# A change to a kernel

A Trainium2 kernel in raw Bass. Each change is traced through the code before it is run; then its result is given, and at the end why.

## The inputs

From the reference program:

~~~python
kernel_name = 'mk_perceiver_d1_seqx_r4_0f7a23'
~~~

The reference program's inputs, by name, type and shape:

~~~text
x: float32 [8, 64, 256]
ctx_1024: float32 [8, 1601, 256]
mask_BxSxS2_bf0: bool [8, 64, 1601]
L0_xattn_Wq: float32 [256, 256]
L0_xattn_bq: float32 [256]
L0_xattn_Wk: float32 [256, 256]
L0_xattn_bk: float32 [256]
L0_xattn_Wv: float32 [256, 256]
L0_xattn_bv: float32 [256]
L0_xattn_Wo: float32 [256, 256]
L0_xattn_bo: float32 [256]
L0_attn_Wq: float32 [16, 16, 256]
L0_attn_bq: float32 [16, 16]
L0_attn_Wk: float32 [16, 16, 256]
L0_attn_bk: float32 [16, 16]
L0_attn_Wv: float32 [16, 16, 256]
L0_attn_bv: float32 [16, 16]
L0_attn_Wo: float32 [256, 256]
L0_attn_bo: float32 [256]
L0_ffn_W_r: float32 [256, 256]
L0_ffn_W_k: float32 [256, 256]
L0_ffn_W_v: float32 [256, 256]
L0_ffn_mu_r: float32 [256]
L0_ffn_mu_k: float32 [256]
~~~

## The kernel

This version passes the check below. Parts that the changes do not touch are left out, as marked.

~~~python
import concourse.bass as bass
from concourse import mybir
from contextlib import ExitStack
# ... lines 4 to 9 stand in the diff
AX = mybir.AxisListType
P = 128
C_ID, C_PAIR, C_HEAD, C_SIDE = 0, 128, 160, 168
CONSTS = 176
class Ring:
    def __init__(self, banks, filled, freed, per_batch=0):
        self.banks, self.filled, self.freed = banks, filled, freed
        self.n, self.turns = len(banks), per_batch // len(banks)
    def bank(self, u):
        return self.banks[u % self.n]
    def count(self, u, batch):
        return batch * self.turns + u // self.n if self.turns else u // self.n
    def wait_free(self, eng, u, batch=0):
        if u >= self.n:
            eng.wait_ge(self.freed[u % self.n], self.count(u, batch))
    def wait_filled(self, eng, u, batch=0):
        eng.wait_ge(self.filled[u % self.n], self.count(u, batch) + 1)
    def last_fills(self, us):
        last = {}
        for u in us:
            last[u % self.n] = u
        return [(n, u // self.n + 1) for n, u in last.items()]
    def wait_taken(self, eng, us, batch=0):
        for n, count in self.last_fills(us):
            eng.wait_ge(self.freed[n], batch * self.turns + count if self.turns else count)
# ... lines 35 to 37 left out
):
    B, LQ, D = x.shape
    LK = ctx.shape[1]
    H = 16
    DK = D // H
    DH = D // P
    G = H // 2
    PAIR = 2 * DK
    KT = -(-LK // P)
    KTAIL = LK - (KT - 1) * P
    KPAD = KT * P
    CH = 402
    NCH = 4
    KS = NCH * CH
    T = B * LQ
    TJ = T // P
    LAST = B - 1
    QSCALE = -1.0 / DK ** 0.5
# ... lines 56 to 61 stand in the diff
    NK = DH * NCH
    SIDE = [
        [("V", 0), ("V", 1), ("V", 2)],
# ... lines 65 to 70 left out
        [],
# ... lines 72 to 78 stand in the diff
            order += [("PT", g, f) for f in range(len(PT_TILES))] + side[g]
        return {item: n for n, item in enumerate(order)}
    USE, USE_LAST = uses(SIDE), uses(SIDE_LAST)
    PER = len(USE)
# ... lines 83 to 88 stand in the diff
        def sem(name):
            return stack.enter_context(nc.semaphore(name))
        context = sb("context", [P, KT, D], F32)
# ... lines 92 to 105 left out
        wo = sb("wo", [P, DH, D], F32)
        attnT = sb("attnT", [P, DH, T], F32)
        xres = sb("xres", [P, TJ, D], F32)
# ... lines 109 to 115 left out
        pair_recip = sb("pair_recip", [P, 4, PAIR], F32)
        recipT = sb("recipT", [P, P], F32)
        prod = sb("prod", [P, 2, LQ], F32)
# ... lines 119 to 124 stand in the diff
        ident = cst[:, C_ID:C_ID + P]
        pair_mask = cst[:, C_PAIR:C_PAIR + PAIR]
        head_mask = cst[:, C_HEAD:C_HEAD + H // DH]
        side_mask = cst[:, C_SIDE:C_SIDE + 2]
        flat_pT = probsT[:, :, :, :].rearrange("p a b c -> p (a b c)")
        flat_p = probs[:, :, :].rearrange("p a b -> p (a b)")
        flat_v = values[:, :, :].rearrange("p a b -> p (a b)")
        flat_c = context[:, :, :].rearrange("p a b -> p (a b)")
        flat_k = keysT[:, :, :, :].rearrange("p a b c -> p (a b c)")
        def part(flat, at, *shape):
            size = 1
            for s in shape:
                size *= s
            v = flat[:, at:at + size]
            if len(shape) == 2:
                return v.rearrange("p (a b) -> p a b", b=shape[1])
            if len(shape) == 3:
                return v.rearrange("p (a b c) -> p a b c", b=shape[1], c=shape[2])
            return v.rearrange("p (a b c d) -> p a b c d", b=shape[1], c=shape[2], d=shape[3])
        xn = part(flat_p, 0, TJ, D)
# ... lines 145 to 150 left out
        score_banks = stack.enter_context(nc.psum_tensor("score_banks", [P, NCH, 512], F32))
        ring_banks = [stack.enter_context(nc.psum_tensor(f"ring{n}", [P, 512], F32)) for n in range(3)]
        pv_bank = stack.enter_context(nc.psum_tensor("pv_bank", [P, 512], F32))
        q_dram = nc.dram_tensor("q_stacks", (B, 3 * PAIR, G, P), F32, kind="Internal").ap()
# ... lines 155 to 162 left out
        stacked = [sem(f"stacked{g}") for g in range(G)]
        tail_w_loaded = sem("tail_w_loaded")
        out_stored = sem("out_stored")
        dve_step = sem("dve_step")
# ... lines 167 to 174 stand in the diff
        mask_ready = sem("mask_ready")
        scores_ready = sem("scores_ready")
        masked_ready = sem("masked_ready")
        probs_ready = sem("probs_ready")
        recip_step = sem("recip_step")
        pair_recip_ready = sem("pair_recip_ready")
        pv_ready = sem("pv_ready")
# ... lines 182 to 228 stand in the diff
            sp.dma_start(xres[:, :, :], x.rearrange("(j b) q d -> (b q) j d", b=2)).then_inc(x_loaded, 16)
            sp.dma_start(cst[:, :], consts).then_inc(x_loaded, 16)
            def load_context(b):
                src = ctx[b] if type(b) is int else \
# ... lines 233 to 313 left out
            for g in range(G):
                sp.wait_ge(stacked[g], 48 * B)
            for n, w in enumerate((sWq, sWk, sWv, sWo, fWr, fWk, fWv)):
                w = w.rearrange("h d e -> (h d) e") if len(w.shape) == 3 else w
# ... lines 318 to 324 stand in the diff
        def _(pool):
            for n, v in enumerate((bq, bk)):
# ... lines 327 to 339 left out
            for n, v in enumerate((mu_r, mu_k)):
                pool.dma_start(mus[:, n, 0, :], v.rearrange("(t p) -> p t", p=P),
                               allow_slow_non_contiguous=True).then_inc(small_loaded, 16)
# ... lines 343 to 357 stand in the diff
                ring.wait_filled(act, u, b)
                src = ring.bank(u)[:, :].rearrange("p (t k) -> p t k", t=DH)[:, :, 0:width]
                copy(ctxT_hi[:, :, 2 * n * P:2 * n * P + width], src).then_inc(hi_ready, 1)
            def keys_hi(n, u, b, first=False):
# ... lines 362 to 366 left out
                nc.scalar.activation(keysT[:, 0, half, c * CH:(c + 1) * CH].bitcast(F32R), ring.bank(u)[:, 0:CH],
                                     ACT.Identity, bias=cols[:, 1, half:half + 1]).then_inc(hi_ready, 1)
            def exps(b, g):
                s = b * G + g
                act.wait_ge(masked_ready, s + 1)
# ... lines 372 to 378 stand in the diff
            act.wait_ge(small_loaded, SMALL)
# ... lines 380 to 384 left out
            def body(b, last):
                for g in range(G):
# ... lines 387 to 399 left out
                    for kind, n in (SIDE_LAST if last else SIDE)[g]:
# ... lines 401 to 403 left out
                        if kind == "W":
                            ring.wait_filled(act, u, b)
                            copy(wT(n)[:, :, :], ring.bank(u)[:, :].rearrange("p (t d) -> p t d", t=DH))\
# ... lines 407 to 440 stand in the diff
            def link(ins):
# ... lines 442 to 466 stand in the diff
                nc.vector.tensor_scalar(qT[:, half, :], ring.bank(u)[:, :], cols[:, 0, half:half + 1], QSCALE,
                                        ALU.add, ALU.mult).then_inc(ring.freed[u % 3], 1)
# ... lines 469 to 475 left out
            flat = [v.rearrange("p a b c d -> p (a b c d)") for v in (q_pair, q_pair_hi, q_pair_lo)]
# ... lines 477 to 521 left out
            def body(b, last):
                made = 0
                for g in range(G):
# ... lines 525 to 529 left out
                    for kind, n in (SIDE_LAST if last else SIDE)[g]:
                        u = use((kind, n), last)
                        if kind == "V":
                            ring.wait_filled(dve, u, b)
                            tiles = min(2, KT - 2 * n)
                            nc.vector.tensor_tensor(
                                values[:, 2 * n:2 * n + tiles, :],
                                ring.bank(u)[:, 0:tiles * D].rearrange("p (t d) -> p t d", d=D),
                                bv_row[:, 0:tiles, :], ALU.add).then_inc(ring.freed[u % 3], 1)
# ... lines 539 to 544 stand in the diff
                        nc.vector.reciprocal(precip[:, :], psums[:, g - 2:g + 2]).then_inc(recip_step, 1)
# ... lines 546 to 549 left out
                    if g % 4 == 3:
# ... lines 551 to 555 left out
                        at = b * LQ
                        dst = attnT[:, g // 4, at:at + LQ] if type(b) is int else attnT[:, g // 4, bass.ds(at, LQ)]
                        nc.vector.tensor_tensor(dst, prod[:, 0, :], prod[:, 1, :], ALU.add).then_inc(pv_free, 1)
# ... lines 559 to 654 stand in the diff
                for n, (a, c) in enumerate(terms):
                    last = nc.tensor.matmul(dst, a, c, start=(n == 0), stop=(n == len(terms) - 1))
                return last
            def context_transposes(n, u, b, wait):
# ... lines 659 to 661 left out
                bank = ring.bank(u)
# ... lines 663 to 677 left out
            def project_values(n, u, b):
                ring.wait_free(pe, u, b)
                for i, t in enumerate(range(2 * n, min(2 * n + 2, KT))):
                    ks = slice(t * P, (t + 1) * P)
                    last = three_passes(ring.bank(u)[:, i * D:(i + 1) * D],
# ... lines 683 to 688 stand in the diff
                if g % 4 == 0:
# ... lines 690 to 718 left out
            def body(b, last_batch):
                for g in range(G):
# ... lines 721 to 733 left out
                    for kind, n in (SIDE_LAST if last_batch else SIDE)[g]:
# ... lines 735 to 739 left out
                        elif kind == "W":
                            ring.wait_free(pe, u, b)
                            if n == 0:
                                pe.wait_ge(tail_w_loaded, 16 * NW)
                            for half in range(DH):
                                for t in range(DH):
                                    at = half * D + t * P
# ... lines 747 to 752 stand in the diff
                            project_keys(n, u, b, False)
                    if g % 4 == 3:
                        need = [use(("PT", i, f), last_batch) for i in range(g - 3, g + 1) for f in range(len(PT_TILES))]
# ... lines 756 to 759 left out
                        for t in range(KT):
                            for p in range(4):
                                ch = (g - 3 + p) * PAIR
                                last = nc.tensor.matmul(pv_bank[p * PAIR:(p + 1) * PAIR, 0:P],
                                                        values[:, t, ch:ch + PAIR], probsT[:, p, t, :],
                                                        start=(t == 0), stop=(t == KT - 1))
                        last.then_inc(pv_ready, 1)
# ... lines 767 to 861 stand in the diff
        "L0_attn_Wq", "L0_attn_bq", "L0_attn_Wk", "L0_attn_bk", "L0_attn_Wv", "L0_attn_bv",
# ... lines 863 to 872 left out
def kernel(**inputs):
# ... lines 874 to 879 left out
    for name in _INS:
        a = _np.ascontiguousarray(inputs[name])
        arrays[f"in_{name}_dram"] = a
        args.append(nc.dram_tensor(f"in_{name}_dram", a.shape, _mybir.dt.from_np(a.dtype), kind="ExternalInput").ap())
    a = shape_constants(_np)
    arrays["in_consts_dram"] = a
    args.append(nc.dram_tensor("in_consts_dram", a.shape, _mybir.dt.from_np(a.dtype), kind="ExternalInput").ap())
    args.append(nc.dram_tensor("out_0_dram", (8, 64, 256), _mybir.dt.float32, kind="ExternalOutput").ap())
# ... lines 888 to 890 left out
~~~

## The check

Each version is built for the chip and then run in the instruction-level simulator with its race detector on. The run must end, and the outputs must be finite and agree with the reference within bounds. A version can fail by a data race, a semaphore race, a deadlock, NaN or inf, wrong values, a read of memory that it has not written, or a refusal by the build. The simulator fills memory that was never written with NaN and refuses most reads of bytes that still belong to an earlier tile.

## Change 1, to the kernel above

~~~diff
--- before.py
+++ after.py
@@ -4,6 +4,7 @@
 F32 = mybir.dt.float32
 F32R = mybir.dt.float32r
 BF16 = mybir.dt.bfloat16
+I32 = mybir.dt.int32
 U8 = mybir.dt.uint8
 ALU = mybir.AluOpType
 ACT = mybir.ActivationFunctionType
@@ -56,6 +57,7 @@
     MASKED = 2.0 ** 60
     PADDED = 2.0 ** 100
     EPS = 1e-5
+    RSQRT_SEED = 0x5F3759DF
     assert T % P == 0 and KS >= LK and CH % 2 == 0 and 2 * LQ == P
     PT_TILES = [range(0, 4), range(4, 7), range(7, 10), range(10, 13)]
     NV = NC = (KT + 1) // 2
@@ -72,7 +74,8 @@
     ]
     NW = 7
     SIDE_LAST = [SIDE[0], SIDE[1], [("V", 6), ("W", 0), ("W", 1)], [("W", 2), ("W", 3)],
-                 [("W", 4), ("W", 5)], [("W", 6)], [], []]
+                 [("W", 4), ("W", 5)], [("W", 6), ("Y", 0), ("Y", 1)], [("Y", 2), ("X", 0), ("X", 1)], [("X", 2)]]
+    EARLY = TJ - 1
     def uses(side):
         order = []
         for g in range(G):
@@ -83,6 +86,12 @@
     FIRST = [("X", 0), ("X", 1), ("Q", 0), ("Q", 1)] + [("C", n) for n in range(NC)] + [("K", n) for n in range(NK)]
     FUSE = {item: n for n, item in enumerate(FIRST)}
     BASE = len(FIRST)
+    STAGES = ["Y", "X", "QK", "V", "S0", "S1", "T0", "T1", "O", "OT", "Y2", "X3", "F", "FV"]
+    SKEW = [0, 2, 4, 5]
+    TAIL = sorted(((n, j) for n in range(len(STAGES)) for j in range(TJ) if j >= EARLY or n >= 2),
+                  key=lambda nj: (nj[0] + SKEW[nj[1]], nj[1]))
+    TAIL = [(STAGES[n], j) for n, j in TAIL]
+    TUSE = {item: n for n, item in enumerate(TAIL)}
     with ExitStack() as stack:
         def sb(name, shape, dt):
             return stack.enter_context(nc.sbuf_tensor(name, shape, dt))
@@ -119,6 +128,8 @@
         stats = sb("stats", [P, TJ, 6], F32)
         mv = sb("mv", [P, TJ, 2], F32)
         rstd = sb("rstd", [P, TJ], F32)
+        newton = sb("newton", [P, 5, TJ], F32)
+        newton_bits = sb("newton_bits", [P, 1, TJ], I32)
         sbv_col = sb("sbv_col", [P, 3, DH], F32)
         sbo_row = sb("sbo_row", [P, D], F32)
         mus = sb("mus", [P, 2, 2, DH], F32)
@@ -167,8 +178,6 @@
         act_step = sem("act_step")
         pads_ready = sem("pads_ready")
         xn_ready = sem("xn_ready")
-        var_ready = sem("var_ready")
-        std_ready = sem("std_ready")
         q_pair_ready = sem("q_pair_ready")
         weights_ready = sem("weights_ready")
         hi_ready = sem("hi_ready")
@@ -182,47 +191,44 @@
         prod_ready = sem("prod_ready")
         pv_free = sem("pv_free")
         ring = Ring(ring_banks, [sem(f"filled{n}") for n in range(3)], [sem(f"freed{n}") for n in range(3)], PER)
-        tail_banks = [score_banks[:, n, :] for n in range(NCH)] + [r[:, :] for r in ring_banks]
-        tring = Ring(tail_banks, [sem(f"tfilled{n}") for n in range(7)], [sem(f"tfreed{n}") for n in range(7)])
+        tail_banks = [score_banks[:, n, :] for n in range(NCH)] + [r[:, :] for r in ring_banks] + [pv_bank[:, :]]
+        tring = Ring(tail_banks, [sem(f"tfilled{n}") for n in range(8)], [sem(f"tfreed{n}") for n in range(8)])
         assert PER % 3 == 0
         def use(item, last=False):
             return BASE + (USE_LAST if last else USE)[item]
-        TAIL = [("Y", j) for j in range(TJ)] + [("X2", 0), ("X2", 1)]
-        TAIL += [("Q2", 0), ("Q2", 1), ("K2", 0), ("K2", 1)] + [("V2", j) for j in range(TJ)]
-        for n in range(TJ * DH + 1):
-            if n < TJ * DH:
-                TAIL.append(("S2", n))
-            if n >= 1:
-                TAIL.append(("P2", n - 1))
-        TAIL += [("O2", 0), ("O2", 1)] + [("Y2", j) for j in range(TJ)] + [("X3", 0), ("X3", 1)]
-        TAIL += [("FK", 0), ("FK", 1)] + [("FR", j) for j in range(TJ)] + [("FV", j) for j in range(TJ)]
-        TUSE = {item: n for n, item in enumerate(TAIL)}
         w_nat = part(flat_k, 0, NW, DH, D)
         wT6 = part(flat_c, 0, 6, DH, D)
         wT1 = sb("wT1", [P, DH, D], F32)
         def wT(n):
             return wT6[:, n] if n < 6 else wT1
         W_Q, W_K, W_V, W_O, W_FR, W_FK, W_FV = range(NW)
-        xn2 = part(flat_p, 0, TJ, D)
-        xnT2 = part(flat_p, TJ * D, DH, T)
-        q2T = part(flat_v, 0, DH, T)
-        k2T = part(flat_v, DH * T, DH, T)
-        k2_diag = part(flat_pT, 0, 2, H // DH, LQ)
-        p2 = part(flat_pT, 1024, 2, H // DH, LQ)
-        p2T = part(flat_pT, 2048, TJ * DH, T)[:, :, :]
-        v2 = part(flat_k, 0, B, G, PAIR)
-        x3T = part(flat_p, TJ * D, DH, T)
-        xprev = part(flat_v, 0, DH, T)
-        xrT = part(flat_pT, 0, DH, T)
-        xkT = part(flat_pT, DH * T, DH, T)
-        kaT = part(flat_pT, 2 * DH * T, DH, T)
-        gate = part(flat_pT, 3 * DH * T, TJ, D)
-        shifted2_ready = sem("shifted2_ready")
-        exp2_ready = sem("exp2_ready")
+        HH = H // DH
+        VW = DK + 1
+        at_k = NW * DH * D
+        xn2 = part(flat_k, at_k, TJ, D)
+        xnT2 = part(flat_k, at_k + TJ * D, TJ, DH, P)
+        q2T = part(flat_k, 0, TJ, DH, P)
+        k2T = part(flat_k, TJ * DH * P, TJ, P)
+        xrT = part(flat_k, TJ * (DH + 1) * P, TJ, DH, P)
+        xkT = part(flat_k, TJ * (2 * DH + 1) * P, TJ, DH, P)
+        k2_diag = part(flat_pT, 0, 2 * DH * 2, HH, LQ)
+        p2T = part(flat_pT, 2 * DH * 2 * HH * LQ, 2 * DH, 4, P)
+        p2 = part(flat_p, 0, 2 * DH, HH, LQ)
+        v2 = part(flat_v, 0, TJ * 2, G, 2 * VW)
+        o2 = part(flat_v, TJ * 2 * G * 2 * VW, TJ, D)
+        kaT, gate = xnT2, xn2
+        xn2_ready = sem("xn2_ready")
+        q2_ready = sem("q2_ready")
         diag_ready = sem("diag_ready")
-        p2_ready = sem("p2_ready")
-        mixed_ready = sem("mixed_ready")
-        small2 = sb("small2", [P, 3, H // DH], F32)
+        ones_ready = sem("ones_ready")
+        p2_ready = [sem("p2_ready0"), sem("p2_ready1")]
+        xn3_ready = sem("xn3_ready")
+        scaled_ready = sem("scaled_ready")
+        relu_ready = sem("relu_ready")
+        ka_ready = sem("ka_ready")
+        sum_ready = sem("sum_ready")
+        small2 = sb("small2", [P, 2, HH], F32)
+        recip2 = sb("recip2", [P, H], F32)
         block = stack.enter_context(nc.Block())
         @block.sync
         def _(sp):
@@ -318,7 +324,7 @@
                 sp.dma_start(w_nat[:, n], w.rearrange("(t p) n -> p t n", p=P)).then_inc(tail_w_loaded, 16)
             out_t = out.rearrange("(j b) q d -> (b q) j d", b=2)
             for j in range(TJ):
-                tring.wait_taken(sp, [TUSE["FV", j]])
+                sp.wait_ge(sum_ready, j + 1)
                 sp.dma_start(out_t[:, j, :], xres[:, j, :]).then_inc(out_stored, 16)
             sp.wait_ge(out_stored, 16 * TJ)
         @block.gpsimd
@@ -343,15 +349,21 @@
             pool.memset(ctxT_hi[:, :, LK:KPAD].bitcast(F32), 0.0).then_inc(pads_ready, 1)
             pool.memset(ctxT_lo[:, :, LK:KPAD].bitcast(F32), 0.0).then_inc(pads_ready, 1)
             pool.memset(mask_add[:, LK:KS], PADDED).then_inc(pads_ready, 1)
+            for j in range(TJ):
+                pool.wait_ge(q2_ready, j + 1)
+                if j >= 2:
+                    tring.wait_filled(pool, TUSE["S1", j - 2])
+                for b2 in range(2):
+                    nc.gpsimd.tensor_tensor(
+                        k2_diag[:, (j % 2) * 4 + 2 + b2],
+                        k2T[:, j, b2 * LQ:(b2 + 1) * LQ].unsqueeze(1).broadcast_to([P, HH, LQ]),
+                        head_mask.unsqueeze(2).broadcast_to([P, HH, LQ]), ALU.mult).then_inc(diag_ready, 1)
         SMALL = 16 * 12
         PADS = 3
         @block.scalar
         def _(act):
             def copy(dst, src):
                 return nc.scalar.activation(dst, src, ACT.Copy)
-            def sqrt_of_variance(n):
-                act.wait_ge(var_ready, n)
-                nc.scalar.activation(rstd[:, :], rstd[:, :], ACT.Sqrt).then_inc(std_ready, 1)
             def context_hi(n, u, b):
                 tiles = min(2, KT - 2 * n)
                 width = P * tiles if n < NC - 1 else KTAIL
@@ -372,7 +384,6 @@
                 nc.scalar.activation(probs[:, g % 2, 0:KS], probs[:, g % 2, 0:KS], ACT.Exp,
                                      bias=xmin[:, g % 2:g % 2 + 1], scale=-1.0,
                                      accum_out=psums[:, g:g + 1]).then_inc(probs_ready, 1)
-            sqrt_of_variance(1)
             for n in range(2):
                 ring.wait_filled(act, FUSE["X", n])
                 copy(xnT[:, n, :], ring.bank(FUSE["X", n])[:, :]).then_inc(ring.freed[FUSE["X", n] % 3], 1)
@@ -407,34 +418,61 @@
                                 .then_inc(ring.freed[u % 3], 1)
                         if kind == "K":
                             keys_hi(n, u, b)
+                        if kind == "X":
+                            ring.wait_filled(act, u, b)
+                            nc.scalar.activation(xnT2[:, n].rearrange("p t c -> p (t c)"), ring.bank(u)[:, 0:D], ACT.Copy)\
+                                .then_inc(ring.freed[u % 3], 1)
             with act.Fori(0, LAST) as b:
                 body(b, False)
             body(LAST, True)
-            def take(item, dst, src=None, func=ACT.Copy, **more):
-                u = TUSE[item]
+            act.wait_ge(pv_free, 2 * B + 1)
+            for stage, j in TAIL:
+                u = TUSE[stage, j]
+                if stage in ("Y", "O", "Y2", "FV"):
+                    continue
                 tring.wait_filled(act, u)
-                nc.scalar.activation(dst, tring.bank(u)[:, :] if src is None else src(tring.bank(u)), func, **more)\
-                    .then_inc(tring.freed[u % tring.n], 1)
-            sqrt_of_variance(2)
-            for n in range(2):
-                take(("X2", n), xnT2[:, n, :])
-            for n in range(DH):
-                take(("Q2", n), q2T[:, n, :], func=ACT.Identity, bias=sbv_col[:, 0, n:n + 1])
-            for n in range(DH):
-                take(("K2", n), k2T[:, n, :], func=ACT.Identity, bias=sbv_col[:, 1, n:n + 1])
-            for n in range(TJ * DH):
-                act.wait_ge(shifted2_ready, n + 1)
-                nc.scalar.activation(p2[:, n % 2], p2[:, n % 2], ACT.Exp, scale=DK ** -0.5).then_inc(exp2_ready, 1)
-                if n >= 1:
-                    take(("P2", n - 1), p2T[:, n - 1])
-            take(("P2", TJ * DH - 1), p2T[:, TJ * DH - 1])
-            for n in range(DH):
-                take(("O2", n), attnT[:, n, :], func=ACT.Identity, bias=sbv_col[:, 2, n:n + 1])
-            sqrt_of_variance(3)
-            for n in range(2):
-                take(("X3", n), x3T[:, n, :])
-            for j in range(TJ):
-                take(("FR", j), gate[:, j, :], src=lambda k: k[:, 0:D], func=ACT.Sigmoid)
+                bank, freed = tring.bank(u), tring.freed[u % tring.n]
+                if stage == "X":
+                    copy(xnT2[:, j].rearrange("p t c -> p (t c)"), bank[:, 0:D]).then_inc(freed, 1)
+                elif stage == "QK":
+                    for half in range(DH):
+                        nc.scalar.activation(q2T[:, j, half], bank[:, half * P:(half + 1) * P],
+                                             ACT.Identity, bias=sbv_col[:, 0, half:half + 1])
+                    nc.scalar.activation(k2T[:, j], bank[:, 3 * P:4 * P], ACT.Identity, bias=sbv_col[:, 1, 1:2])\
+                        .then_inc(q2_ready, 1)
+                elif stage == "V":
+                    for h2 in range(2):
+                        last = nc.scalar.activation(
+                            v2[:, 2 * j:2 * j + 2, :, h2 * VW:h2 * VW + DK].rearrange("p b g d -> p (b g) d"),
+                            bank[:, :].rearrange("p (a h d) -> p a h d", h=2, d=DK)[:, :, h2, :],
+                            ACT.Identity, scale=pair_mask[:, h2 * DK:h2 * DK + 1])
+                    last.then_inc(freed, 1)
+                elif stage in ("S0", "S1"):
+                    half = int(stage[1])
+                    tring.wait_taken(act, [u])
+                    rows = p2[:, (j % 2) * 2 + half]
+                    nc.scalar.activation(rows, rows, ACT.Exp, scale=DK ** -0.5).then_inc(p2_ready[half], 1)
+                elif stage in ("T0", "T1"):
+                    if j >= 2:
+                        tring.wait_filled(act, TUSE["O", j - 2])
+                    copy(p2T[:, (j % 2) * 2 + int(stage[1])], bank[:, :].rearrange("p (g c) -> p g c", c=P))                        .then_inc(freed, 1)
+                elif stage == "OT":
+                    for half in range(DH):
+                        last = nc.scalar.activation(attnT[:, half, j * P:(j + 1) * P], bank[:, half * P:(half + 1) * P],
+                                                    ACT.Identity, bias=sbv_col[:, 2, half:half + 1])
+                    last.then_inc(freed, 1)
+                elif stage == "X3":
+                    for n, dst in ((0, xrT), (1, xkT)):
+                        for half in range(DH):
+                            last = nc.scalar.activation(dst[:, j, half], bank[:, half * P:(half + 1) * P],
+                                                        ACT.Copy, scale=mus[:, n, 0, half:half + 1])
+                    last.then_inc(scaled_ready, 1)
+                elif stage == "F":
+                    keys = kaT[:, j].rearrange("p t c -> p (t c)")
+                    nc.scalar.activation(keys, bank[:, 0:D], ACT.Relu).then_inc(relu_ready, 1)
+                    nc.scalar.activation(gate[:, j], bank[:, D:2 * D], ACT.Tanh, scale=0.5).then_inc(freed, 1)
+                    act.wait_ge(relu_ready, j + 1)
+                    nc.scalar.activation(keys, keys, ACT.Square).then_inc(ka_ready, 1)
         @block.vector
         def _(dve):
             steps = [0]
@@ -442,25 +480,44 @@
                 steps[0] += 1
                 ins.then_inc(dve_step, 1)
                 dve.wait_ge(dve_step, steps[0])
-            def layernorm(n, dst):
-                for j in range(TJ):
+            def layernorm(tiles, dst, ready):
+                j0, n = tiles[0], len(tiles)
+                for j in tiles:
                     last = nc.vector.bn_stats(stats[:, j, :], xres[:, j, :])
                 link(last)
-                for j in range(TJ):
+                for j in tiles:
                     last = nc.vector.bn_aggr(mv[:, j, :], stats[:, j, :])
                 link(last)
-                nc.vector.tensor_scalar(rstd[:, :], mv[:, :, 1], EPS, None, ALU.add).then_inc(var_ready, 1)
-                dve.wait_ge(std_ready, n)
-                link(nc.vector.reciprocal(rstd[:, :], rstd[:, :]))
-                for j in range(TJ):
+                v = [newton[:, i, 0:n] for i in range(3)]
+                y, t, bits = newton[:, 3, 0:n], newton[:, 4, 0:n], newton_bits[:, 0, 0:n]
+                link(nc.vector.tensor_scalar(v[0], mv[:, j0:j0 + n, 1], EPS, None, ALU.add))
+                nc.vector.tensor_scalar(v[1], v[0], 0.25, None, ALU.mult)
+                nc.vector.tensor_scalar(v[2], v[0], 0.0625, None, ALU.mult)
+                link(nc.vector.tensor_scalar(bits, v[0].bitcast(I32), 1, None, ALU.logical_shift_right))
+                link(nc.vector.tensor_scalar(y.bitcast(I32), bits, -1, RSQRT_SEED, ALU.mult, ALU.add))
+                for i in range(3):
+                    if n == 1:
+                        link(nc.vector.scalar_tensor_tensor(out=t, in0=y, scalar=v[i], in1=y, op0=ALU.mult, op1=ALU.mult))
+                    else:
+                        link(nc.vector.tensor_tensor(t, y, y, ALU.mult))
+                        link(nc.vector.tensor_tensor(t, t, v[i], ALU.mult))
+                    link(nc.vector.scalar_tensor_tensor(out=y, in0=t, scalar=-3.0, in1=y, op0=ALU.add, op1=ALU.mult))
+                link(nc.vector.tensor_scalar(rstd[:, j0:j0 + n], y, -0.125, None, ALU.mult))
+                for j in tiles:
                     nc.vector.tensor_scalar(dst[:, j, :], xres[:, j, :], mv[:, j, 0:1], rstd[:, j:j + 1],
-                                            ALU.subtract, ALU.mult).then_inc(xn_ready, 1)
+                                            ALU.subtract, ALU.mult).then_inc(ready, 1)
+            def output_projected(j, bank, freed, wait_sum):
+                nc.vector.tensor_tensor(xres[:, j, :], bank[:, 0:D], xres[:, j, :], ALU.add).then_inc(freed, 1)
+                wait_sum()
+                layernorm([j], xn2, xn2_ready)
+                nc.vector.tensor_tensor(xres[:, j, :], xres[:, j, :], sbo_row[:, :], ALU.add)
             dve.wait_ge(x_loaded, 32)
-            layernorm(1, xn)
+            layernorm(range(TJ), xn, xn_ready)
             dve.wait_ge(w_loaded, 48)
             link(nc.vector.tensor_copy(wk_hi[:, :, :], w_raw[:, 1]))
             nc.vector.tensor_tensor(wk_lo[:, :, :], w_raw[:, 1], wk_hi[:, :, :], ALU.subtract).then_inc(weights_ready, 1)
             dve.wait_ge(small_loaded, SMALL)
+            nc.vector.tensor_scalar(mus[:, :, 1, :], mus[:, :, 0, :], -1.0, 1.0, ALU.mult, ALU.add)
             for half in range(DH):
                 u = FUSE["Q", half]
                 ring.wait_filled(dve, u)
@@ -539,6 +596,11 @@
                         elif kind in "CK":
                             made += 1
                             (context_lo if kind == "C" else keys_lo)(n, u, b, (b + 1) * HI + made)
+                        elif kind == "Y":
+                            if n == 0:
+                                dve.wait_ge(tail_w_loaded, 16 * NW)
+                            ring.wait_filled(dve, u, b)
+                            output_projected(n, ring.bank(u), ring.freed[u % 3], lambda: ring.wait_taken(dve, [u], b))
                     if g % 4 == 2:
                         h = 2 * b + g // 4
                         dve.wait_ge(probs_ready, b * G + g + 2)
@@ -559,96 +621,74 @@
             with dve.Fori(0, LAST) as b:
                 body(b, False)
             body(LAST, True)
-            def bank_of(item):
-                u = TUSE[item]
+            ones = v2.rearrange("p b g (h d) -> p (b g) h d", h=2)[:, :, :, DK]
+            nc.vector.tensor_copy(ones, pair_mask.rearrange("p (h d) -> p h d", h=2)[:, :, 0].unsqueeze(1)
+                                  .broadcast_to([P, TJ * 2 * G, 2])).then_inc(ones_ready, 1)
+            for stage, j in TAIL:
+                if stage in ("X", "V", "T0", "T1", "OT", "F"):
+                    continue
+                u = TUSE[stage, j]
                 tring.wait_filled(dve, u)
-                return tring.bank(u), tring.freed[u % tring.n]
-            for j in range(TJ):
-                y, freed = bank_of(("Y", j))
-                nc.vector.tensor_tensor(xres[:, j, :], y[:, 0:D], xres[:, j, :], ALU.add).then_inc(freed, 1)
-            tring.wait_taken(dve, [TUSE["Y", j] for j in range(TJ)])
-            layernorm(2, xn2)
-            for j in range(TJ):
-                last = nc.vector.tensor_tensor(xres[:, j, :], xres[:, j, :], sbo_row[:, :], ALU.add)
-            link(last)
-            link(nc.vector.tensor_scalar(mus[:, :, 1, :], mus[:, :, 0, :], -1.0, 1.0, ALU.mult, ALU.add))
-            def diag(n):
-                j, half = divmod(n, DH)
-                for b2 in range(2):
-                    m = 2 * n + b2
-                    if m >= 2:
-                        tring.wait_filled(dve, TUSE["S2", (m - 2) // 2])
-                    at = (2 * j + b2) * LQ
-                    nc.vector.tensor_tensor(
-                        k2_diag[:, m % 2], k2T[:, half, at:at + LQ].unsqueeze(1).broadcast_to([P, H // DH, LQ]),
-                        head_mask.unsqueeze(2).broadcast_to([P, H // DH, LQ]), ALU.mult).then_inc(diag_ready, 1)
-            for j in range(TJ):
-                v, freed = bank_of(("V2", j))
-                for b2 in range(2):
-                    last = nc.vector.tensor_tensor(
-                        v2[:, 2 * j + b2], v[:, b2 * D:(b2 + 1) * D].rearrange("p (g c) -> p g c", c=PAIR),
-                        pair_mask.unsqueeze(1).broadcast_to([P, G, PAIR]), ALU.mult)
-                last.then_inc(freed, 1)
-            tring.wait_taken(dve, [TUSE["K2", 0], TUSE["K2", 1]])
-            diag(0)
-            def softmax_end(n):
-                dve.wait_ge(exp2_ready, n + 1)
-                link(nc.vector.tensor_reduce(small2[:, 1, :], p2[:, n % 2], AX.X, ALU.add))
-                link(nc.vector.reciprocal(small2[:, 2, :], small2[:, 1, :]))
-                nc.vector.tensor_tensor(p2[:, n % 2], p2[:, n % 2],
-                                        small2[:, 2, :].unsqueeze(2).broadcast_to([P, H // DH, LQ]),
-                                        ALU.mult).then_inc(p2_ready, 1)
-            for n in range(TJ * DH):
-                if n + 1 < TJ * DH:
-                    diag(n + 1)
-                s, freed = bank_of(("S2", n))
-                s = s[:, :].rearrange("p (h k) -> p h k", k=LQ)
-                link(nc.vector.tensor_reduce(small2[:, 0, :], s, AX.X, ALU.max))
-                if n >= 2:
-                    tring.wait_filled(dve, TUSE["P2", n - 2])
-                nc.vector.tensor_tensor(p2[:, n % 2], s,
-                                        small2[:, 0, :].unsqueeze(2).broadcast_to([P, H // DH, LQ]),
-                                        ALU.subtract).then_inc(freed, 1)
-                tring.wait_taken(dve, [TUSE["S2", n]])
-                nc.vector.engine_nop().then_inc(shifted2_ready, 1)
-                if n >= 1:
-                    softmax_end(n - 1)
-            softmax_end(TJ * DH - 1)
-            for j in range(TJ):
-                y, freed = bank_of(("Y2", j))
-                nc.vector.tensor_tensor(xres[:, j, :], y[:, 0:D], xres[:, j, :], ALU.add).then_inc(freed, 1)
-            tring.wait_taken(dve, [TUSE["Y2", j] for j in range(TJ)])
-            layernorm(3, xn2)
-            xp = xprev.rearrange("p t (b q) -> p t b q", q=LQ)
-            x3 = x3T.rearrange("p t (b q) -> p t b q", q=LQ)
-            link(nc.vector.memset(xp[:, :, :, 0:1], 0.0))
-            tring.wait_taken(dve, [TUSE["X3", 0], TUSE["X3", 1]])
-            for half in range(DH):
-                last = nc.vector.tensor_copy(xp[:, half, :, 1:LQ], x3[:, half, :, 0:LQ - 1])
-            link(last)
-            for n, dst in ((1, xkT), (0, xrT)):
-                for half in range(DH):
-                    last = nc.vector.tensor_scalar(dst[:, half, :], x3T[:, half, :], mus[:, n, 0, half:half + 1], None, ALU.mult)
-                link(last)
-                for half in range(DH):
-                    nc.vector.scalar_tensor_tensor(
-                        out=dst[:, half, :], in0=xprev[:, half, :], scalar=mus[:, n, 1, half:half + 1],
-                        in1=dst[:, half, :], op0=ALU.mult, op1=ALU.add).then_inc(mixed_ready, 1)
-            for half in range(DH):
-                k, freed = bank_of(("FK", half))
-                link(nc.vector.tensor_scalar(kaT[:, half, :], k[:, :], 0.0, None, ALU.max))
-                nc.vector.tensor_tensor(kaT[:, half, :], kaT[:, half, :], kaT[:, half, :], ALU.mult).then_inc(freed, 1)
-            for j in range(TJ):
-                tring.wait_taken(dve, [TUSE["FR", j]])
-                v, freed = bank_of(("FV", j))
-                link(nc.vector.tensor_tensor(gate[:, j, :], v[:, 0:D], gate[:, j, :], ALU.mult))
-                nc.vector.tensor_tensor(xres[:, j, :], gate[:, j, :], xres[:, j, :], ALU.add).then_inc(freed, 1)
+                bank, freed = tring.bank(u), tring.freed[u % tring.n]
+                if stage == "Y":
+                    output_projected(j, bank, freed, lambda: tring.wait_taken(dve, [u]))
+                elif stage == "QK":
+                    if j >= 2:
+                        tring.wait_filled(dve, TUSE["S0", j - 2])
+                    for b2 in range(2):
+                        if b2:
+                            dve.wait_ge(q2_ready, j + 1)
+                        at = 2 * P + b2 * LQ
+                        last = nc.vector.scalar_tensor_tensor(
+                            out=k2_diag[:, (j % 2) * 4 + b2], in0=bank[:, at:at + LQ].unsqueeze(1).broadcast_to([P, HH, LQ]),
+                            scalar=sbv_col[:, 1, 0:1], in1=head_mask.unsqueeze(2).broadcast_to([P, HH, LQ]),
+                            op0=ALU.add, op1=ALU.mult)
+                    last.then_inc(freed, 1)
+                elif stage in ("S0", "S1"):
+                    half = int(stage[1])
+                    s = bank[:, :].rearrange("p (h k) -> p h k", k=LQ)
+                    link(nc.vector.tensor_reduce(small2[:, half, :], s, AX.X, ALU.max))
+                    if j >= 2:
+                        tring.wait_filled(dve, TUSE["T0" if half == 0 else "T1", j - 2])
+                    nc.vector.tensor_tensor(p2[:, (j % 2) * 2 + half], s,
+                                            small2[:, half, :].unsqueeze(2).broadcast_to([P, HH, LQ]),
+                                            ALU.subtract).then_inc(freed, 1)
+                elif stage == "O":
+                    o = bank[:, 0:G * 2 * VW].rearrange("p (h d) -> p h d", d=VW)
+                    link(nc.vector.reciprocal(recip2[:, :], o[:, :, DK]))
+                    nc.vector.tensor_tensor(o2[:, j].rearrange("p (h d) -> p h d", d=DK), o[:, :, 0:DK],
+                                            recip2[:, :].unsqueeze(2).broadcast_to([P, H, DK]), ALU.mult).then_inc(freed, 1)
+                elif stage == "Y2":
+                    nc.vector.tensor_tensor(xres[:, j, :], bank[:, 0:D], xres[:, j, :], ALU.add).then_inc(freed, 1)
+                    tring.wait_taken(dve, [u])
+                    layernorm([j], xn2, xn3_ready)
+                elif stage == "X3":
+                    dve.wait_ge(scaled_ready, j + 1)
+                    for n, dst in ((0, xrT), (1, xkT)):
+                        for half in range(DH):
+                            mixed = dst[:, j, half].rearrange("p (b q) -> p b q", q=LQ)[:, :, 1:LQ]
+                            before = bank[:, half * P:(half + 1) * P].rearrange("p (b q) -> p b q", q=LQ)[:, :, 0:LQ - 1]
+                            last = nc.vector.scalar_tensor_tensor(
+                                out=mixed, in0=before, scalar=mus[:, n, 1, half:half + 1], in1=mixed,
+                                op0=ALU.mult, op1=ALU.add)
+                    last.then_inc(freed, 1)
+                elif stage == "FV":
+                    tring.wait_taken(dve, [TUSE["F", j]])
+                    nc.vector.scalar_tensor_tensor(out=gate[:, j], in0=gate[:, j], scalar=1.0, in1=bank[:, 0:D],
+                                                   op0=ALU.add, op1=ALU.mult).then_inc(freed, 1)
+                    tring.wait_taken(dve, [u])
+                    nc.vector.scalar_tensor_tensor(out=xres[:, j, :], in0=gate[:, j], scalar=0.5, in1=xres[:, j, :],
+                                                   op0=ALU.mult, op1=ALU.add).then_inc(sum_ready, 1)
         @block.tensor
         def _(pe):
             def transposes(dst, srcs):
                 for n, src in enumerate(srcs):
                     rows, width = src.shape[0], src.shape[1]
                     last = nc.tensor.transpose(dst[0:width, n * P:n * P + rows], src, ident[0:rows, 0:rows])
+                return last
+            def accumulate(dst, terms):
+                for n, (a, c) in enumerate(terms):
+                    last = nc.tensor.matmul(dst, a, c, start=(n == 0), stop=(n == len(terms) - 1))
                 return last
             def three_passes(dst, terms):
                 terms = [t for ah, al, bh, bl in terms for t in ((ah, bh), (al, bh), (ah, bl))]
@@ -683,6 +723,10 @@
                                         [(ctxT_hi[:, d, ks], ctxT_lo[:, d, ks], wv_hi[:, d, :], wv_lo[:, d, :])
                                          for d in range(DH)])
                 last.then_inc(ring.filled[u % 3], 1)
+            def project_output(j, bank, w):
+                return accumulate(bank[:, 0:D], [(attnT[:, t, j * P:(j + 1) * P], w[:, t, :]) for t in range(DH)])
+            def transpose_tokens(j, bank):
+                return transposes(bank, [xn2[:, j, half * P:(half + 1) * P] for half in range(DH)])
             def scores(b, g):
                 if type(b) is not int or b * G + g > 0:
                     pe.wait_ge(masked_ready, b * G + g)
@@ -747,6 +791,13 @@
                                     last = nc.tensor.transpose(ring.bank(u)[:, at:at + P],
                                                                w_nat[:, n, t, half * P:(half + 1) * P], ident)
                             last.then_inc(ring.filled[u % 3], 1)
+                        elif kind == "Y":
+                            ring.wait_free(pe, u, b)
+                            project_output(n, ring.bank(u), wo).then_inc(ring.filled[u % 3], 1)
+                        elif kind == "X":
+                            ring.wait_free(pe, u, b)
+                            pe.wait_ge(xn2_ready, n + 1)
+                            transpose_tokens(n, ring.bank(u)).then_inc(ring.filled[u % 3], 1)
                         else:
                             if n == 0:
                                 ring.wait_taken(pe, [use(("C", m)) for m in range(NC)], b)
@@ -767,95 +818,75 @@
             with pe.Fori(0, LAST) as b:
                 body(b, False)
             body(LAST, True)
-            def fill(item, dst, terms):
-                u = TUSE[item]
-                for n, (a, c) in enumerate(terms):
-                    last = nc.tensor.matmul(dst, a, c, start=(n == 0), stop=(n == len(terms) - 1))
-                return last
-            def begin(item):
-                u = TUSE[item]
-                tring.wait_free(pe, u)
-                return tring.bank(u), tring.filled[u % tring.n]
-            ring.wait_taken(pe, [use(("PT", G - 1, f), True) for f in range(len(PT_TILES))] + [use(("W", NW - 1), True)], LAST)
+            ring.wait_taken(pe, [use(("PT", G - 1, f), True) for f in range(len(PT_TILES))] + [use(("X", EARLY - 1), True)], LAST)
             pe.wait_ge(masked_ready, B * G)
             pe.wait_ge(pv_free, 2 * B + 1)
-            for j in range(TJ):
-                k, filled = begin(("Y", j))
-                fill(("Y", j), k[:, 0:D], [(attnT[:, t, j * P:(j + 1) * P], wo[:, t, :]) for t in range(DH)])\
-                    .then_inc(filled, 1)
-            pe.wait_ge(xn_ready, 2 * TJ)
-            for half in range(DH):
-                k, filled = begin(("X2", half))
-                transposes(k, [xn2[:, j, half * P:(half + 1) * P] for j in range(TJ)]).then_inc(filled, 1)
-            tring.wait_taken(pe, [TUSE["X2", 0], TUSE["X2", 1]])
-            for name, w in (("Q2", W_Q), ("K2", W_K)):
-                for half in range(DH):
-                    k, filled = begin((name, half))
-                    fill((name, half), k[:, :], [(wT(w)[:, t, half * P:(half + 1) * P], xnT2[:, t, :]) for t in range(DH)])\
-                        .then_inc(filled, 1)
-            for j in range(TJ):
-                k, filled = begin(("V2", j))
-                for b2 in range(2):
-                    at = (2 * j + b2) * LQ
-                    for t in range(DH):
-                        for h2 in range(2):
-                            last = nc.tensor.matmul(k[h2 * LQ:(h2 + 1) * LQ, b2 * D:(b2 + 1) * D],
-                                                    xnT2[:, t, at:at + LQ], wT(W_V)[:, t, :],
-                                                    start=(t == 0), stop=(t == DH - 1), skip_group_check=True)
-                last.then_inc(filled, 1)
-            tring.wait_taken(pe, [TUSE["Q2", 0], TUSE["Q2", 1], TUSE["K2", 0], TUSE["K2", 1]])
-            def transpose_p2(n):
-                k, filled = begin(("P2", n))
-                pe.wait_ge(p2_ready, n + 1)
-                flat = p2[:, n % 2].rearrange("p h k -> p (h k)")
-                transposes(k, [flat[:, i * P:(i + 1) * P] for i in range(4)]).then_inc(filled, 1)
-            for n in range(TJ * DH):
-                j, half = divmod(n, DH)
-                k, filled = begin(("S2", n))
-                pe.wait_ge(diag_ready, 2 * n + 2)
-                for b2 in range(2):
-                    at = (2 * j + b2) * LQ
-                    last = nc.tensor.matmul(k[b2 * LQ:(b2 + 1) * LQ, :], q2T[:, half, at:at + LQ],
-                                            k2_diag[:, b2].rearrange("p h k -> p (h k)"), start=True, stop=True)
-                last.then_inc(filled, 1)
-                if n >= 1:
-                    transpose_p2(n - 1)
-            transpose_p2(TJ * DH - 1)
-            tring.wait_taken(pe, [TUSE["V2", j] for j in range(TJ)] + [TUSE["P2", n] for n in range(TJ * DH)])
-            for half in range(DH):
-                k, filled = begin(("O2", half))
-                for b in range(B):
-                    j, b2 = divmod(b, 2)
-                    pT = p2T[:, j * DH + half].rearrange("p (g c) -> p g c", c=P)
-                    for p in range(4):
-                        last = nc.tensor.matmul(k[p * PAIR:(p + 1) * PAIR, b * LQ:(b + 1) * LQ],
-                                                v2[:, b, 4 * half + p, :], pT[:, p, b2 * LQ:(b2 + 1) * LQ],
-                                                start=True, stop=True, skip_group_check=True)
-                last.then_inc(filled, 1)
-            tring.wait_taken(pe, [TUSE["O2", 0], TUSE["O2", 1]])
-            for j in range(TJ):
-                k, filled = begin(("Y2", j))
-                fill(("Y2", j), k[:, 0:D], [(attnT[:, t, j * P:(j + 1) * P], wT(W_O)[:, t, :]) for t in range(DH)])\
-                    .then_inc(filled, 1)
-            pe.wait_ge(xn_ready, 3 * TJ)
-            for half in range(DH):
-                k, filled = begin(("X3", half))
-                transposes(k, [xn2[:, j, half * P:(half + 1) * P] for j in range(TJ)]).then_inc(filled, 1)
-            pe.wait_ge(mixed_ready, 2)
-            for half in range(DH):
-                k, filled = begin(("FK", half))
-                fill(("FK", half), k[:, :], [(wT(W_FK)[:, t, half * P:(half + 1) * P], xkT[:, t, :]) for t in range(DH)])\
-                    .then_inc(filled, 1)
-            pe.wait_ge(mixed_ready, 4)
-            for j in range(TJ):
-                k, filled = begin(("FR", j))
-                fill(("FR", j), k[:, 0:D], [(xrT[:, t, j * P:(j + 1) * P], wT(W_FR)[:, t, :]) for t in range(DH)])\
-                    .then_inc(filled, 1)
-            tring.wait_taken(pe, [TUSE["FK", 0], TUSE["FK", 1]])
-            for j in range(TJ):
-                k, filled = begin(("FV", j))
-                fill(("FV", j), k[:, 0:D], [(kaT[:, t, j * P:(j + 1) * P], wT(W_FV)[:, t, :]) for t in range(DH)])\
-                    .then_inc(filled, 1)
+            for stage, j in TAIL:
+                u = TUSE[stage, j]
+                tring.wait_free(pe, u)
+                bank = tring.bank(u)
+                if stage == "Y":
+                    last = project_output(j, bank, wo)
+                elif stage == "X":
+                    pe.wait_ge(xn2_ready, j + 1)
+                    last = transpose_tokens(j, bank)
+                elif stage == "QK":
+                    if j >= EARLY:
+                        tring.wait_taken(pe, [TUSE["X", j]])
+                    for n, w in enumerate((W_Q, W_K)):
+                        for half in range(DH):
+                            at = (n * DH + half) * P
+                            last = accumulate(bank[:, at:at + P], [(wT(w)[:, t, half * P:(half + 1) * P], xnT2[:, j, t])
+                                                                   for t in range(DH)])
+                elif stage == "V":
+                    for b2 in range(2):
+                        for t in range(DH):
+                            for h2 in range(2):
+                                last = nc.tensor.matmul(bank[h2 * LQ:(h2 + 1) * LQ, b2 * D:(b2 + 1) * D],
+                                                        xnT2[:, j, t, b2 * LQ:(b2 + 1) * LQ], wT(W_V)[:, t, :],
+                                                        start=(t == 0), stop=(t == DH - 1), skip_group_check=True)
+                elif stage in ("S0", "S1"):
+                    half = int(stage[1])
+                    tring.wait_taken(pe, [TUSE["QK", j]])
+                    if half:
+                        pe.wait_ge(diag_ready, 2 * j + 2)
+                    for b2 in range(2):
+                        last = nc.tensor.matmul(bank[b2 * LQ:(b2 + 1) * LQ, :], q2T[:, j, half, b2 * LQ:(b2 + 1) * LQ],
+                                                k2_diag[:, (j % 2) * 4 + half * 2 + b2].rearrange("p h k -> p (h k)"),
+                                                start=True, stop=True)
+                elif stage in ("T0", "T1"):
+                    half = int(stage[1])
+                    pe.wait_ge(p2_ready[half], j + 1)
+                    flat = p2[:, (j % 2) * 2 + half].rearrange("p h k -> p (h k)")
+                    last = transposes(bank, [flat[:, i * P:(i + 1) * P] for i in range(4)])
+                elif stage == "O":
+                    tring.wait_taken(pe, [TUSE[s, j] for s in ("V", "T0", "T1")])
+                    if j == 0:
+                        pe.wait_ge(ones_ready, 1)
+                    for g in range(G):
+                        for b2 in range(2):
+                            last = nc.tensor.matmul(bank[b2 * LQ:(b2 + 1) * LQ, g * 2 * VW:(g + 1) * 2 * VW],
+                                                    p2T[:, (j % 2) * 2 + g // 4, g % 4, b2 * LQ:(b2 + 1) * LQ],
+                                                    v2[:, 2 * j + b2, g, :], start=True, stop=True, skip_group_check=True)
+                elif stage == "OT":
+                    tring.wait_taken(pe, [TUSE["O", j]])
+                    last = transposes(bank, [o2[:, j, half * P:(half + 1) * P] for half in range(DH)])
+                elif stage == "Y2":
+                    tring.wait_taken(pe, [TUSE["OT", j]])
+                    last = project_output(j, bank, wT(W_O))
+                elif stage == "X3":
+                    pe.wait_ge(xn3_ready, j + 1)
+                    last = transpose_tokens(j, bank)
+                elif stage == "F":
+                    tring.wait_taken(pe, [TUSE["X3", j]])
+                    for half in range(DH):
+                        accumulate(bank[:, half * P:(half + 1) * P],
+                                   [(wT(W_FK)[:, t, half * P:(half + 1) * P], xkT[:, j, t]) for t in range(DH)])
+                    last = accumulate(bank[:, D:2 * D], [(xrT[:, j, t], wT(W_FR)[:, t, :]) for t in range(DH)])
+                else:
+                    pe.wait_ge(ka_ready, j + 1)
+                    last = accumulate(bank[:, 0:D], [(kaT[:, j, t], wT(W_FV)[:, t, :]) for t in range(DH)])
+                last.then_inc(tring.filled[u % tring.n], 1)
 _INS = ["x", "ctx_1024", "mask_BxSxS2_bf0",
         "L0_xattn_Wq", "L0_xattn_bq", "L0_xattn_Wk", "L0_xattn_bk", "L0_xattn_Wv", "L0_xattn_bv",
         "L0_xattn_Wo", "L0_xattn_bo",
~~~

### Trace

1. Hunks in diff order.
- Constants: I32, RSQRT_SEED, EARLY = 3.
- SIDE_LAST gains Y0..Y2 and X0..X2. TAIL becomes a skewed list of (stage, j).
- Adds `newton`, `newton_bits`. Drops var_ready and std_ready.
- `tring` grows from 7 to 8 banks, with pv_bank.
- Overlays on keysT, probsT, probs and values are redrawn. New semaphores appear.
- SP stores wait on sum_ready. Pool builds half of k2_diag.
- ACT, DVE and PE tails are rewritten. layernorm uses Newton steps instead of Sqrt.

2. Sizes. B = 8, T = 512, TJ = 4, D = 256, DH = 2, HH = 8, VW = 17. PT_TILES ends at 13, so KT = 13.
- In flat_k, q2T is 0..1024, k2T to 1536, xrT to 2560, xkT to 3584, which is exactly the end of w_nat. xn2 runs to 4608 and xnT2 to 5632. keysT's declaration is left out; index forms `keysT[:, 0, half, ...]` with KS = 1608 suggest 2*2*1608 = 6432.
- In probsT, k2_diag is 8*512 = 4096 and p2T 4*512 = 2048, total 6144 of 4*13*128 = 6656.
- In values, v2 is 8*8*34 = 2176 and o2 1024, total 3200 of 3328.
- p2 is 2048, inside two rows of 1664. All fit.

3. Does early xn2 overwrite live keys? DVE does `dve.wait_ge(tail_w_loaded, 16 * NW)` at Y0. SP issues those loads only after `sp.wait_ge(stacked[g], 48 * B)` for every g. The w_nat area already overwrites keysT after that same wait. The stacking DMAs themselves are left out, and this wait covers all of their counts.

4. Early Y. Y2 reads attnT for batches 4 and 5, in batch 7 at g = 6. Those sums precede batch 7 by a whole batch of pv_bank turns; the exact pv wait is in left-out lines. PE X0 at g = 6 waits xn2_ready 1, and DVE makes it at g = 5 from a bank PE filled earlier. X2 at g = 7 needs Y2 from g = 6. No cycle.

5. Ring hand-over. PE waits taken for the four PT uses of g = 7 and X2: five consecutive uses, so all three banks. X2's release by ACT also covers X0 and X1, since ACT is a strict FIFO and each engine-attached increment fires on completion. score_banks are covered by `masked_ready, B * G`, pv_bank by `pv_free, 2 * B + 1`.

6. Releases of each tail bank, one per use:
- Y by DVE, X by ACT, QK by DVE, V by ACT, S0 and S1 by DVE.
- T0 and T1 by ACT, O by DVE, OT by ACT, Y2 by DVE, X3 by DVE.
- F by ACT, FV by DVE after its first instruction.
So count u // 8 + 1 matches. ACT's QK use has no release, but DVE releases only after b2 = 1, which follows `dve.wait_ge(q2_ready, j + 1)`.

7. Cross-slot waits and deadlock. Keys are n + SKEW.
- QK2 (6) waits S0,0 (4), and QK3 (7) waits S0,1 (6).
- S0,2 (8) waits T0,0 (6), and S0,3 (9) waits T0,1 (8).
- T0,2 (10) waits O0 (8), and T0,3 (11) waits O1 (10).
Every wait points to an earlier item. All consumers walk TAIL order, and the consumer of u needs only items up to u. Pool needs q2_ready and S1 of j-2. PE S1 waits `diag_ready, 2 * j + 2`, two increments per j from one engine. No cycle.

8. QK bank. For b2 = 0 DVE reads columns 2P.. while ACT reads the same bank for q2T and k2T, unordered. Both accesses are reads. The Trainium skill's PSUM page says that even two reads of one bank and quadrant by ScalarE and VectorE collide on silicon. Would the check report it? No memory race by value exists here; whether the simulator models read-read bank collisions is not shown. This stays an open risk. Elsewhere X3 waits scaled_ready, and ACT never reads the S banks, only p2 after `tring.wait_taken(act, [u])`.

9. Newton. With s the seed, t = v s², y = (t-3)s = -2y1. The next round uses v/4 and gives 4y2, the third uses v/16 and gives -8y3; times -0.125 is y3. The seed arithmetic passes through fp32, and rounding 0x5F3759DF costs only low mantissa bits, removed by the iterations. The Trainium skill's DVE operands page says a logical shift works on raw bits and takes a raw immediate, so shift by 1 must be encoded as integer; the builder's encoding is not printed. Dependent instructions are linked. v[1] and v[2] are unlinked but precede two links on the same in-order queue before their use.

10. Attention. QK puts k half 0 at 2P and half 1 at 3P. DVE adds sbv_col[:,1,0] and masks half 0; ACT adds bias [1,1] for half 1 and Pool masks it. The k2_diag slot (j%2)*4 + half*2 + b2 agrees in all three engines.
p2 rows are (b2, q) and columns (h, k). A transposed chunk has rows (h2, k), and V rows are h2*64 + k, scaled by pair_mask. `ones` fills column DK of each head with the mask, so O column 16 of each 17 is the softmax sum. The reciprocal of it scales o2. The V bias is added at OT, valid since weights sum to one. Columns 272 ≤ 512.

11. Are v2's bytes all written before O? V writes columns 0..15 and 17..32; `ones` writes 16 and 33; PE waits V taken and ones_ready. DVE writes `ones` after its last pv step, which waited for PE's final values read. No stale bytes.

12. Accumulation groups. In V, the two h2 groups sit in different quadrants. In QK and F, each group finishes before the next start, and start clears bits, not data. O's matmuls are single. Sound.

13. Channel mixing. ACT writes x*mu into xrT and xkT. DVE adds (1-mu)*previous into q = 1..63, leaving q = 0 with zero predecessor. mus row 1 is computed early from small_loaded data. Gate: (tanh(x/2)+1)*v, times 0.5, equals sigmoid*v. kaT over xnT2[j] is written after V j has read it; gate over xn2[j] after X3 j. ReLU then Square is ordered by relu_ready, and DVE FV waits F taken. The store waits `sum_ready, j + 1`, incremented in order of j.

14. Operands. STT in QK and X3 has one PSUM input. Pool touches only SBUF. ACT.Copy takes a per-partition scale; the ScalarE page allows pointer scales. Eight PSUM banks are used, as before. SBUF growth is under 200 bytes.

15. Weighing: no ordering, count or value fault is certain. The riskiest new access is DVE's first read of the QK bank beside ACT's reads. Its release and later overwriting are closed by `dve.wait_ge(q2_ready, j + 1)`, while read against read changes no data in a happens-before check. Integer immediates come second. The forecast is a pass.

Verdict before the run: it passes the check (chance of passing: 76 in 100).

### Result

The version failed with a data race.

~~~text
PsumBankConflict: PSUM bank conflict (core 0): Activation READ(score_banks) and the earlier DVE READ(score_banks) both use PSUM bank 0, partitions 0-31, and nothing orders them: the earlier instruction is DVE instruction #474 and engine Activation is only synchronized with DVE instructions through #472.
Prior Instruction I-1210 : DVE TensorScalarPtr wait:S[tfilled0]>=1 out=[dt.float32@probsT_set:[[6656, 128], [1, 512]]] in=[dt.float32@score_banks_set+256:[[2048, 128], [0, 8], [1, 64]], dt.float32@sbv_col_set+2:[[6, 128], [1, 1]], dt.float32@cst_set+160:[[176, 128], [1, 8], [0, 64]]] op0=AluOpType.add reverse0=False op1=AluOpType.mult reverse1=False apply_transpose=False is_tensor_scalar_addr=False is_scalar_tensor_tensor=True is_tensor_tensor_scan=False negate_second_output=False 
Current Instruction I-646 : ACT Activation wait:S[tfilled0]>=1 out=[dt.float32@keysT_set:[[6432, 128], [1, 128]]] in=[dt.float32@score_banks_set:[[2048, 128], [1, 128]], dt.float32@sbv_col_set:[[6, 128], [1, 1]], 1, 0] func=ActivationFunctionType.Identity 
~~~

## Trying a fix

Step 8 found it: DVE I-1210 (`score_banks_set+256`, `b2 = 0`) and ACT I-646 (first `q2T` copy) follow only `tfilled0`. DVE must await `q2_ready` before either read. X3, the other bank read by both engines in the tail, already has `scaled_ready`.

~~~diff
--- before.py
+++ after.py
@@ -636,7 +636,6 @@
                     if j >= 2:
                         tring.wait_filled(dve, TUSE["S0", j - 2])
+                    dve.wait_ge(q2_ready, j + 1)
                     for b2 in range(2):
-                        if b2:
-                            dve.wait_ge(q2_ready, j + 1)
                         at = 2 * P + b2 * LQ
                         last = nc.vector.scalar_tensor_tensor(
~~~

ACT increments `q2_ready` on its last read of the QK bank, so both DVE reads now follow all three ACT reads. DVE already awaited this count one instruction later, and ACT needs nothing from either of DVE's two QK products to reach it, so no cycle or count is added. The remaining risk is a fault hidden later in the new tail, such as the integer immediates or an unlinked overlay; the printed orders look sound. Chance of passing: 85 in 100.

The patched version passed the check.

The run confirms that the new order satisfies the race detector and that the outputs agree with the reference; the patched version was not run on a chip. The patch cures the fault: no DVE read of the QK bank can start before ACT has finished its own. It gives up only the overlap of DVE's `b2 = 0` product with those reads, and the rest of the change stays. The printed tail shows no other place to mend.

## Why change 1 failed

The rule that decides the case is in the message and in the PSUM page of the Trainium skill: two different engines that use one bank and quadrant must be ordered, two reads at disjoint columns included.

Before the change ACT alone read the K2 banks. DVE built `k2_diag` from `k2T` in SBUF, after `tring.wait_taken(dve, [TUSE["K2", 0], TUSE["K2", 1]])`.

A chip would be harmed too if the streams overlap, likely since one fill releases both: the page measured error status 1004 and mostly wrong data in colliding reads.

The trace in hindsight. Step 8 found the exact pair, "DVE reads columns 2P.. while ACT reads the same bank ... unordered", and cited the page by which ACT and DVE reads collide. It then set this aside with "Both accesses are reads" and "No memory race by value exists here". Step 15 repeated that read against read "changes no data in a happens-before check" and held that no ordering fault was certain. That assumed the detector looks only at values, although the missing order had been found and the check's list of failures does not limit a data race to accesses that change data.

The code showed it too: in X3, `dve.wait_ge(scaled_ready, j + 1)` stands before all DVE reads of the shared bank, while in QK the wait stood under `if b2:`. Step 15 is right that the `q2_ready` line closes the bank's release and later overwriting, but in the failing version that line did not guard DVE's first read, which the step itself named the riskiest access. The releases in step 6 and the order of the waits in step 7 hold on recount.

To carry over. When a change lets two engines use one PSUM bank in the same 32-partition quadrant, check that waits order every access of one engine against those of the other, from the first loop pass on. Two consumers of the same fill are such a pair. Disjoint columns and read-only access do not excuse the pair.
